# A change to a kernel

A Trainium2 kernel in raw Bass. Each change is traced through the code before it is run; then its result is given, and at the end why.

## The inputs

From the reference program:

~~~python
kernel_name = 'mk_flamingo_gated_d2_seqx_r8_11a623'
~~~

The reference program's inputs, by name, type and shape:

~~~text
x: float32 [16, 128, 128]
ctx_1024: float32 [16, 128, 128]
g_xattn: float32 [2]
g_ffn: float32 [2]
L0_xattn_Wq: float32 [128, 128]
L0_xattn_bq: float32 [128]
L0_xattn_Wk: float32 [128, 128]
L0_xattn_bk: float32 [128]
L0_xattn_Wv: float32 [128, 128]
L0_xattn_bv: float32 [128]
L0_xattn_Wo: float32 [128, 128]
L0_xattn_bo: float32 [128]
L0_ffn_router_w: float32 [128, 8]
L0_ffn_router_b: float32 [8]
L0_ffn_w1: float32 [8, 128, 1024]
L0_ffn_w2: float32 [8, 512, 128]
L1_xattn_w_q: float32 [128, 128]
L1_xattn_w_k: float32 [128, 128]
L1_xattn_w_v: float32 [128, 128]
L1_xattn_w_o: float32 [128, 128]
L1_ffn_W1: float32 [8, 128, 512]
L1_ffn_b1: float32 [8, 512]
L1_ffn_W2: float32 [8, 512, 128]
L1_ffn_b2: float32 [8, 128]
~~~

## The kernel

This version passes the check below. Parts that the changes do not touch are left out, as marked.

~~~python
import numpy as np
import concourse.bass as bass
from concourse import mybir
from contextlib import ExitStack
class Chain:
    def __init__(self, eng, sem):
        self.eng, self.sem, self.k = eng, sem, 0
    def link(self, ins):
        ins.then_inc(self.sem, 1)
        self.k += 1
        self.eng.wait_ge(self.sem, self.k)
def wait(eng, sem, count):
# ... lines 13 to 15 left out
def build(nc, A, out):
    f32, bf16, i32 = mybir.dt.float32, mybir.dt.bfloat16, mybir.dt.int32
    ALU, ACT, AX = mybir.AluOpType, mybir.ActivationFunctionType, mybir.AxisListType.X
    ds = bass.ds
    NB, T, D = A["x"].shape
    H, HD = 16, 8
    NE = A["rw"].shape[1]
# ... lines 23 to 25 left out
    G, GB = 4, NB // 4
    GT = GB * T
    NTOK = NB * T
    KD = NTOK // T - 1
    K = NE + KD
# ... lines 31 to 36 stand in the diff
    EPS = 1e-5
    GUESS, K1, K2 = 0x5F1FFFF9, 0.703952253, 2.38924456
    VSCALE = (0.375 * K1 ** 5) ** -2
    ROUND = 1.5 * 2.0 ** 23
    PARTS = 3
    SK = PARTS * PARTS * HD
# ... lines 43 to 49 stand in the diff
    def sem(name):
        return ctx.enter_context(nc.semaphore(name))
    def bc(ap, at, n):
        shape = list(ap.shape)
        return ap.unsqueeze(at).broadcast_to(shape[:at] + [n] + shape[at:])
    def scratch(name, shape, dt=f32):
        return nc.dram_tensor(name, shape, dt, kind="Internal").ap()
    with ctx:
# ... lines 58 to 63 left out
        bank = [ctx.enter_context(nc.psum_tensor(f"bank{i}", [128, 512], f32)) for i in range(4)]
# ... lines 65 to 70 left out
        ident = sb("ident", [128, 128])
        before = sb("before", [128, 128], bf16)
        onesb = sb("onesb", [128, 128], bf16)
# ... lines 74 to 79 left out
        iota_p = sb("iota_p", [128, T])
        iota_pb = sb("iota_pb", [128, T], bf16)
# ... lines 82 to 88 stand in the diff
        half_gate = sb("half_gate", [128, 1])
        wq0, wk0, wv0, wo0 = (sb(n, [128, 128]) for n in ("wq0", "wk0", "wv0", "wo0"))
# ... lines 91 to 104 left out
        vals = sb("vals", [128, NB, D])
        vpad = sb("vpad", [128, 2, H // 2, 2, 3 * VW])
        qs = sb("qs", [128, 2, H, 2 * T], bf16)
# ... lines 108 to 113 stand in the diff
        mrow = sb("mrow", [SK, 2, T], bf16)
        osb = sb("osb", [128, 2 * T])
        rl = sb("rl", [128, H])
        an = sb("an", [128, D])
# ... lines 118 to 136 left out
        lw = sb("lw", [128, 3, NB, NE])
        oh = sb("oh", [128, NB, NE])
# ... lines 139 to 141 left out
        pre = sb("pre", [128, 4, 4 + NE])
# ... lines 143 to 147 left out
        ohk = sb("ohk", [128, NB, 3, KP], bf16)
        pm = sb("pm", [128, 3, KP])
        mp3 = sb("mp3", [128, PARTS, NB], bf16)
        mprest = sb("mprest", [128, NB])
        ohm = ctx_s[:, :, :].rearrange("p b d -> p (b d)").bitcast(bf16)[:, 0:NB * 3 * KP].rearrange("p (b a k) -> p b a k", a=3, k=KP)
# ... lines 153 to 164 stand in the diff
        b2r = sb("b2r", [128, R, D])
        xt = qs[:, 0, :, :].rearrange("p h t -> p (h t)").bitcast(f32).rearrange("p (r d) -> p r d", r=XR)
# ... lines 167 to 171 left out
        def s(name):
            if name not in S:
                S[name] = sem("s_" + name)
            return S[name]
        PE, DV, AC, SP, PO = [], [], [], [], []
        ch = {}
        def chain(eng, name):
            if name not in ch:
                ch[name] = Chain(eng, s("chain_" + name))
            return ch[name]
# ... lines 182 to 185 left out
        def rstd(eng, c, nth, lo=0, hi=NB):
            me, mo, ve, vo = (st[:, lo:hi, k] for k in (1, 4, 2, 5))
            diff, total, var, y, t, u, mean, nmr = (lnv[:, k, lo:hi] for k in range(8))
# ... lines 189 to 205 left out
            eng.wait_ge(s("rstd"), nth)
        RSTD_A, RSTD_B, RSTD_C0, RSTD_C, RSTD_D = 1, 2, 3, 4, 5
        def norm_dve(eng, b):
            return eng.tensor_scalar(xn[:, b, :], x[:, b, :], MEAN[:, b:b + 1], RSTD[:, b:b + 1], ALU.subtract, ALU.mult)
# ... lines 210 to 216 stand in the diff
                if not mine:
                    continue
                xn_made[name] += G
                def run(eng, mine=mine, name=name, one=one):
                    eng.wait_ge(s("rstd"), nth)
                    for g in range(G):
# ... lines 223 to 229 stand in the diff
            return ready
        def warm(eng, bank_, n):
            for _ in range(n):
                eng.matmul(bank_, onesb[:, :], fill_b[:, :], start=True, stop=True)
        def load_x(eng, g):
            eng.dma_start(x[:, g * GB:(g + 1) * GB, :], A["x"][g * GB:(g + 1) * GB].rearrange("b t d -> t b d")).then_inc(s(f"x_in{g}"), 16)
        def loads_sp(eng):
            for g in range(G // 2):
                load_x(eng, g)
            for n, t in (("wv0", wv0), ("wo0", wo0), ("wq0", wq0), ("wk0", wk0)):
                eng.dma_start(t[:, :], A[n]).then_inc(s("w0"), 16)
            eng.dma_start(bqk[:, 0, :], A["bq"]).then_inc(s("w0"), 16)
            eng.dma_start(bqk[:, 1, :], A["bk"]).then_inc(s("w0"), 16)
            eng.dma_start(bo_row[:, :], A["bo"]).then_inc(s("w0"), 16)
            eng.dma_start(bv_col[:, :], A["bv"]).then_inc(s("w0"), 16)
            for n, t in (("wk1", wk1), ("wv1", wv1), ("wq1", wq1), ("wo1", wo1)):
                eng.dma_start(t[:, :], A[n]).then_inc(s("w1"), 16)
            eng.dma_start(rw[:, :], A["rw"]).then_inc(s("w1"), 16)
            eng.dma_start(rb[:, :], A["rb"].broadcast_to((128, NE))).then_inc(s("w1"), 16)
            eng.dma_start(b2a[:, :], A["b2"]).then_inc(s("w1"), 16)
            eng.dma_start(b2b[0:NE - 1, :], A["b2"][1:NE, :]).then_inc(s("w1"), 16)
            eng.dma_start(b2b[NE - 1:NE, :], A["b2"][0:1, :]).then_inc(s("w1"), 16)
        SP.append(loads_sp)
        def first_weights(wts, which):
            def sp(eng):
                for e in which:
                    eng.dma_start(wring[:, e, 0:wts.shape[2]], wts[e:e + 1].rearrange("a p w -> (a p) w")).then_inc(s(f"w_in{e}"), 16)
            SP.append(sp)
        first_weights(A["wts0"], range(3))
        def loads_act(eng):
            for g in range(G // 2, G):
                load_x(eng, g)
            eng.dma_start(gates[:, :], A["gates"].broadcast_to((128, 4))).then_inc(s("gates"), 16)
            for g in range(G):
                eng.dma_start(ctx_s[:, g * GB:(g + 1) * GB, :], A["ctx"][g * GB:(g + 1) * GB].rearrange("b t d -> t b d")).then_inc(s(f"ctx{g}"), 16)
# ... lines 265 to 267 left out
        def consts(eng):
            eng.memset(onesb[:, :], 1.0)
            eng.memset(fill_b[:, :], 0.0).then_inc(s("fill"), 1)
            eng.memset(ident[:, :], 0.0).then_inc(s("c0"), 1)
            eng.wait_ge(s("c0"), 1)
            eng.affine_select(out=ident[:, :], in_=ident[:, :], compare_op=ALU.not_equal, fill=1.0,
                              base=0, pattern=[[-1, 128]], channel_multiplier=1).then_inc(s("ident"), 1)
# ... lines 275 to 279 left out
            eng.affine_select(out=onehot_b[:, :, :], in_=onehot_b[:, :, :], compare_op=ALU.not_equal, fill=1.0,
                              base=0, pattern=[[1, NB], [-1, NB]], channel_multiplier=0).then_inc(s("onehot"), 1)
# ... lines 282 to 285 left out
            eng.iota(iota_tile[:, :], pattern=[[1, KD]], base=0, channel_multiplier=0, allow_small_or_imprecise_dtypes=True)
            eng.iota(first_of[:, :], pattern=[[-T, NE]], base=T * (NE - 1), channel_multiplier=0, allow_small_or_imprecise_dtypes=True)
            eng.iota(iota_p[:, :], pattern=[[1, T]], base=0, channel_multiplier=0, allow_small_or_imprecise_dtypes=True)
# ... lines 289 to 301 stand in the diff
                eng.affine_select(out=pick[:, :, :], in_=pick[:, :, :], compare_op=ALU.not_equal, fill=1.0,
                                  base=-i * HU, pattern=[[-1, HU], [0, T]], channel_multiplier=1).then_inc(s("c0"), 1)
# ... lines 304 to 310 left out
            eng.tensor_scalar(half_gate[:, :], tg[:, 3:4], 0.5, None, ALU.mult).then_inc(s("half_gate"), 1)
            eng.tensor_tensor(b2a[:, :], b2a[:, :], b2b[:, :], ALU.add).then_inc(s("b2pair"), 1)
            eng.wait_ge(s("half_gate"), 1)
            eng.wait_ge(s("b2pair"), 1)
            eng.tensor_scalar(b2a[:, :], b2a[:, :], half_gate[0:NE, :], None, ALU.mult).then_inc(s("b2pair"), 1)
# ... lines 316 to 319 left out
        def a_stats(eng):
            c = chain(eng, "dve")
            for b in range(NB):
                if b % GB == 0:
                    eng.wait_ge(s(f"x_in{b // GB}"), 16)
# ... lines 325 to 328 left out
        def a_weights(eng):
            eng.wait_ge(s("onehot"), 1)
            eng.tensor_tensor(ohr[:, :, :], onehot_b[:, :, :], bc(RSTD, 2, NB), ALU.mult).then_inc(s("ohr"), 1)
# ... lines 332 to 338 left out
        def a_pe(eng):
            eng.wait_ge(s("fill"), 1)
            warm(eng, bank[7], WARM[0])
            eng.wait_ge(s("ident"), 1)
# ... lines 343 to 359 left out
            eng.transpose(bank[5][:, 0:NB], sums[:, :], ident[0:NB, 0:NB]).then_inc(s("sumsTp"), 1)
# ... lines 361 to 366 left out
            eng.wait_ge(s("ctxT"), G)
# ... lines 368 to 469 left out
        def ctxmix_act(eng):
            for g in range(G):
# ... lines 472 to 474 left out
                eng.activation(gt[:, g % 2, :], bank[4 + g % 2], ACT.Copy).then_inc(s("gt"), 1)
# ... lines 476 to 496 left out
        def floor_div(eng, c, dst, tmp, src, n, more=0):
            c.link(eng.tensor_scalar(tmp, src, 1.0 / n, (more + 0.5) / n - 0.5, ALU.mult, ALU.add))
            nearest(eng, c, dst, tmp)
        def values():
            def v_pe(eng):
                for g in range(G):
                    eng.wait_ge(s("xbT"), G)
# ... lines 504 to 509 left out
                eng.wait_ge(s("v"), G)
            PE.append(v_pe)
            def v_act(eng):
                for g in range(G):
                    eng.wait_ge(s("vproj"), g + 1)
                    eng.activation(vals[:, g * GB:(g + 1) * GB, :],
                                   bank[g % 2].rearrange("p (b d) -> p b d", b=GB), ACT.Copy).then_inc(s("v"), 1)
            AC.append(v_act)
        def row_out(eng, tag, g, half, src):
            v = rows_d[tag].rearrange("(b t) (w d) -> w t b d", t=T, w=2)[half]
            eng.dma_start(v[:, g * GB:(g + 1) * GB, :], src[:, g * GB:(g + 1) * GB, :]).then_inc(s("rows_" + tag), 16)
# ... lines 521 to 525 left out
        def rank_pe(nth):
            def pe(eng):
                eng.wait_ge(s("oh"), nth)
                eng.matmul(bank[3][:, 0:(NB + 1) * NE], before[:, :], ohb[:, :, :].rearrange("p b e -> p (b e)"), start=True, stop=False)
# ... lines 530 to 535 stand in the diff
            def sp(eng):
                for g in range(G):
# ... lines 538 to 540 left out
        def route_b(xn_ready):
            rank_pe(1)
            values()
            def dve(eng):
                c = chain(eng, "dve")
                eng.wait_ge(s("rank"), 1)
# ... lines 547 to 550 left out
                rank = bank[3][:, 0:NB * NE].rearrange("p (b e) -> p b e", e=NE)
# ... lines 552 to 554 left out
                c.link(eng.tensor_tensor(lw[:, 2, :, :], lw[:, 1, :, :], oh[:, :, :], ALU.mult))
                c.link(eng.reduce_sum(r16[:, 6, :], lw[:, 2, :, :], AX))
                c.link(eng.scalar_tensor_tensor(r16[:, 0, :], r16[:, 3, :], float(T), r16[:, 6, :], ALU.mult, ALU.add))
# ... lines 558 to 564 stand in the diff
                c.link(eng.reduce_sum(te_r[:, 0, :], te_f[:, :, :], AX))
                c.link(eng.tensor_scalar(te_r[:, 1, :], te_r[:, 0, :], float(NE - 1), None, ALU.min))
# ... lines 567 to 573 left out
                eng.tensor_copy(te_i[:, 1, :], te_r[:, 2, :]).then_inc(s("te"), 1)
                c.link(eng.tensor_scalar(inv[:, 1, :], inv[:, 0, :], -1.0, 1.0, ALU.mult, ALU.add))
# ... lines 576 to 588 stand in the diff
                    i = eng.matmul(bank[4][:, 0:3 * KP], ohp[:, b, :], ohk[:, b, :, :].rearrange("p a k -> p (a k)"),
# ... lines 590 to 592 left out
            PE.append(pe2)
            xn_out("b", xn_ready)
        def route_d(xn_ready):
# ... lines 596 to 653 stand in the diff
                    i = eng.matmul(bank[4][:, 0:2 * KT].rearrange("p (a k) -> p a k", a=2), ohp[:, b, :], ohk[:, b, 1:3, 0:KT],
# ... lines 655 to 672 stand in the diff
                self.x, self.first, self.last, self.bank = k % XR, k == 0, k == K - 1, k % 2
            def plus(self, d):
                return Tile(self.k + d)
        def tiles(step):
            def run(eng):
# ... lines 678 to 682 left out
        def b_pe(eng):
# ... lines 684 to 698 left out
            logits(G - 1).then_inc(s("logit"), 1)
        PE.append(b_pe)
        def b_act(eng):
            for g in range(G):
                eng.wait_ge(s("xbTp"), g + 1)
                eng.wait_ge(s("gtp"), G)
                eng.activation(big[:, g * GB:(g + 1) * GB, :], bank[g % 2].rearrange("p (b t) -> p b t", b=GB), ACT.Copy)\
                   .then_inc(s("xbT"), 1)
            eng.wait_ge(s("shifted"), 1)
            eng.activation(lw[:, 1, :, :], lw[:, 0, :, :], ACT.Exp).then_inc(s("lexp"), 1)
        AC.append(b_act)
        def b_dve(eng):
# ... lines 711 to 714 left out
            eng.tensor_tensor(lw[:, 0, :, :], logit[:, :, :], bc(r16[:, 1, :], 2, NE), ALU.subtract).then_inc(s("shifted"), 1)
# ... lines 716 to 720 left out
            eng.tensor_tensor(ohb[:, 0:NB, :], bc(iota_e[:, :], 1, NB), bc(r16[:, 3, :], 2, NE), ALU.is_equal).then_inc(s("oh"), 1)
# ... lines 722 to 729 left out
        def experts_b(wts, meanwhile):
# ... lines 731 to 738 left out
            def fetch(eng, slot, e):
                eng.dma_start(wring[:, slot, 0:W0], wts[e].rearrange("a p w -> (a p) w")).then_inc(w_in[slot], 16)
            def weights(eng, t):
# ... lines 742 to 745 left out
                slot, use = ring(t)
# ... lines 747 to 755 left out
            def up(eng, t):
                slot, use = ring(t)
                wait(eng, n["xT"], t.k + 1)
                wait(eng, n["act"], t.k - 1)
                wait(eng, w_in[slot], (use + 1) * 16)
                P = (pairA, pairB)[t.bank]
                for f in range(2 * C0):
                    g_, o = divmod(f, C0)
                    i = eng.matmul(P[:, g_, o * T:(o + 1) * T], wring[:, slot, f * 128:(f + 1) * 128], xtT[:, t.bank, :],
                                   start=True, stop=True)
                i.then_inc(n["h"], 1)
            def down(eng, t):
                slot, use = ring(t)
# ... lines 769 to 849 left out
            def pool(eng):
                eng.wait_ge(s("gather"), 1)
                eng.wait_ge(s("rows_b"), 16 * 2 * G)
                for k in range(FIRST):
                    gather(eng, Tile(k))
                gate_parts(eng)
                for k in range(FIRST, AHEAD):
                    gather(eng, Tile(k))
                eng.wait_ge(s("scatter"), 1)
                for k in range(K):
                    if k + AHEAD < K:
                        gather(eng, Tile(k + AHEAD))
                    scatter(eng, Tile(k))
            PO.append(pool)
            def sp_back(eng):
                for r in range(R):
# ... lines 866 to 874 stand in the diff
            b2_in = [s(f"b2_in{i}") for i in range(R)]
# ... lines 876 to 880 left out
            def row_in(t):
# ... lines 882 to 892 stand in the diff
            SP.append(sp)
            def turn_over(eng, t):
# ... lines 895 to 902 stand in the diff
                wait(eng, n["half"], i - 1)
                wait(eng, *weights_in(i))
                P = (pairA, pairB)[i % 2]
                for f in range(C1):
                    g_, o = divmod(f, C1 // 2)
                    j = eng.matmul(P[:, g_, o * T:(o + 1) * T], wring[:, i % RW, f * 128:(f + 1) * 128],
                                   xT_all[:, ds(tau, 1), :].rearrange("p a t -> p (a t)"), start=True, stop=True)
                j.then_inc(n["h"], 1)
            def down(eng, i):
# ... lines 912 to 914 left out
                for c_ in range(C1):
                    o = F1 + C1 + c_ * D
                    j = eng.matmul(bank[1 + i % 2][:, 0:D], act[:, i % 2, c_, :], wring[:, i % RW, o:o + D],
                                   start=(c_ == 0), stop=(c_ == C1 - 1))
# ... lines 919 to 930 stand in the diff
                        down(eng, i - 1)
                down(eng, NI - 1)
            PE.append(pe)
# ... lines 934 to 951 left out
                j.then_inc(n["act"], 1)
# ... lines 953 to 960 stand in the diff
                wait(eng, s("xb2"), (i - NE + 3) // 2)
                eng.scalar_tensor_tensor(kept, bank[1 + i % 2][:, 0:D], gate[:, i:i + 1], kept, ALU.mult, ALU.add).then_inc(n["y"], 1)
            def add_b2(eng, t):
                wait(eng, n["y"], last_job(t) - 1)
# ... lines 965 to 983 stand in the diff
                                       in_offset=bass.IndirectOffsetOnAxis(ap=inv_i[:, 0, t:t + 1], axis=0)).then_inc(xt_in[t % XR], 16)
            def gather_b2(eng, t):
                eng.indirect_dma_start(out=b2r[:, t % R, :], out_offset=None, in_=b2pair_d,
                                       in_offset=bass.IndirectOffsetOnAxis(ap=b2_i[:, t:t + 1], axis=0)).then_inc(b2_in[t % R], 16)
            def scatter(eng, t):
                wait(eng, n["y"], last_job(t) + 1)
                wait(eng, s("xb2"), t + 1)
                eng.indirect_dma_start(out=out.rearrange("b t d -> (b t) d"), out_offset=bass.IndirectOffsetOnAxis(ap=inv_i[:, 0, t:t + 1], axis=0),
                                       in_=xs[:, t, D:2 * D], in_offset=None).then_inc(s("y_out_d"), 16)
            def pool(eng):
                eng.wait_ge(s("gather"), 2)
                eng.wait_ge(s("rows_d"), 16 * 2 * G)
                for t in range(XR):
                    gather(eng, t)
                eng.wait_ge(s("b2_i"), 1)
                for t in range(R):
                    gather_b2(eng, t)
                for t in range(TT):
                    scatter(eng, t)
                    if t + XR < TT:
                        gather(eng, t + XR)
                    if t + R < TT:
                        gather_b2(eng, t + R)
# ... lines 1007 to 1016 left out
        def early_keys(eng):
            eng.wait_ge(s("kparts_d"), 16 * 2 * G)
# ... lines 1019 to 1028 left out
        def ready_c(eng, k):
            if k < 2:
                eng.wait_ge(s("xnD"), xn_before["D"] + k + 1)
                eng.wait_ge(s("xnA"), xn_before["A"] + k + 1)
            else:
                eng.wait_ge(s("xnA"), xn_before["A"] + 2 + 2 * (k - 1))
# ... lines 1035 to 1058 left out
        def q_copy(eng, k):
            b, n = CHUNKS[k]
            eng.wait_ge(s("xcTp"), k + 1)
            eng.activation(big[:, b:b + n, :].rearrange("p b t -> p (b t)"), t_bank(k)[:, 0:n * T], ACT.Copy).then_inc(s("xcT"), 1)
        def q_first(eng, k):
            g, mine, w = cols(k)
            eng.wait_ge(s("qproj"), k + 1)
            eng.activation(parts[:, g, 0, mine], p_bank(k)[:, 0:w], ACT.Copy, scale=QS).then_inc(s("q1"), 1)
# ... lines 1067 to 1077 left out
        def q_third(eng, k):
            g, mine, w = cols(k)
# ... lines 1080 to 1086 stand in the diff
                q_product(eng, k)
            warm(eng, bank[7], WARM[5])
        PE.append(q_pe)
# ... lines 1090 to 1101 left out
        def q_pool(eng):
# ... lines 1103 to 1105 left out
            for b in (6, 7, 10, 11, 14, 15):
                norm_dve(eng, b).then_inc(s("xnP"), 1)
        PO.append(q_pool)
# ... lines 1109 to 1115 stand in the diff
            c.link(take(0))
            rstd(eng, c, RSTD_C0, 0, GB)
            norm_dve(eng, 0).then_inc(s("xnD"), 1)
            norm_dve(eng, 2).then_inc(s("xnD"), 1)
# ... lines 1120 to 1142 left out
        def units(step):
            def run(eng):
# ... lines 1145 to 1173 left out
        def x3_out(eng):
            for g in range(G):
                eng.wait_ge(s("x3"), (g + 1) * GB)
# ... lines 1177 to 1240 left out
        def c_act(eng):
            def step(eng, at):
# ... lines 1243 to 1254 left out
                if at.on(1):
                    wait(eng, s("mT"), at.unit(0))
                    wait(eng, s("ST"), at.unit(2))
                    eng.activation(mrow[:, at.half(1), :], mTp, ACT.Copy).then_inc(s("mrow"), 1)
                if at.u % 2 == 1 and late < NCH:
                    q_copy(eng, late)
                if at.u % 2 == 1 and at.on(7):
                    wait(eng, s("anTp"), at.batch(5))
                    wait(eng, s("proj"), at.batch(7))
                    eng.activation(anT[:, :], bank[3][:, 0:T], ACT.Copy).then_inc(s("anT"), 1)
            units(step)(eng)
        AC.append(c_act)
        def c_dve(eng):
            def step(eng, at):
                if at.on(0):
                    wait(eng, s("S"), at.unit(0) + 1)
                    wait(eng, s("mparts"), at.unit(1))
                    eng.reduce_max(maxi[:, at.half(0), :], pairA[:, :, :].rearrange("p a (h t) -> p (a h) t", t=T), AX).then_inc(s("mx"), 1)
# ... lines 1273 to 1286 left out
                if at.u % 2 == 0 and at.on(8):
                    wait(eng, s("proj"), at.batch(6))
                    xb = x[:, at.batch(8):at.batch(8) + 1, :].rearrange("p a d -> p (a d)")
                    eng.tensor_tensor(xb, bank[3][:, T:T + D], xb, ALU.add).then_inc(s("x3"), 1)
# ... lines 1291 to 1295 left out
        def c_pool(eng):
            c = chain(eng, "pool")
            eng.wait_ge(s("v"), G)
            def step(eng, at):
                if at.on(0):
# ... lines 1301 to 1308 left out
                    eng.tensor_tensor(mp[:, 2, :], rest, mp[:, 1, :], ALU.subtract).then_inc(s("mparts"), 1)
# ... lines 1310 to 1320 left out
        PO.append(c_pool)
        def d_rstd(eng):
# ... lines 1323 to 1329 stand in the diff
            first = ohr[:, :, 0:2]
            c.link(eng.tensor_tensor(first, x[:, :, 0:2], bc(MEAN, 2, 2), ALU.subtract))
            c.link(eng.tensor_tensor(first, first, bc(RSTD, 2, 2), ALU.mult))
# ... lines 1333 to 1336 left out
            c.link(eng.tensor_tensor(up, c_, b_, ALU.is_gt))
            c.link(eng.tensor_tensor(c_, c_, up, ALU.subtract))
            c.link(eng.scalar_tensor_tensor(e_, d_, -1.0, c_, ALU.add, ALU.mult))
# ... lines 1340 to 1349 stand in the diff
           L0_xattn_Wo, L0_xattn_bo, L0_ffn_router_w, L0_ffn_router_b, L0_ffn_w1, L0_ffn_w2, L1_xattn_w_q, L1_xattn_w_k,
# ... lines 1351 to 1379 left out
~~~

## The check

Each version is built for the chip and then run in the instruction-level simulator with its race detector on. The run must end, and the outputs must be finite and agree with the reference within bounds. A version can fail by a data race, a semaphore race, a deadlock, NaN or inf, wrong values, a read of memory that it has not written, or a refusal by the build. The simulator fills memory that was never written with NaN and refuses most reads of bytes that still belong to an earlier tile. The race detector takes semaphore waits and drains, with what follows from them, as order. Queue order serves between TensorE's matmuls and transposes, except in the row-tile case below; on another engine it does not order a compute instruction's write after an earlier compute instruction's read, whatever the distance. It also counts as data races, when nothing orders them, two engines on one PSUM bank and 32-partition quadrant, reads included; two matmuls from different row tiles of one tiling mode into one bank and quadrant; and two Pool instructions in which different Q7 cores both read or both write the same 16 partitions, the cores being counted from each operand's start partition. A wait on an engine's compute instruction covers its earlier compute instructions. Most reads of SBUF or PSUM bytes last written under another tensor's name are refused, padding included.

## Change 1, to the kernel above

~~~diff
--- before.py
+++ after.py
@@ -31,6 +31,8 @@
     KP = K + 1
     TT = NTOK // T
     NI = 2 * TT + NE - 1
+    NJ = NI + 1
+    BLOCK = 8
     R = 4
     RW = 2 * R
     XR, AHEAD, FIRST = 8, 6, 4
@@ -43,7 +45,7 @@
     HU = H // 2
     NU = 2 * NB
     VW = 16
-    WARM = (20, 22, 30, 10, 10, 14, 2, 14)
+    WARM = (20, 22, 30, 10, 10, 14, 2, 3, 2, 4)
     ctx = ExitStack()
     def sb(name, shape, dt=f32):
         return ctx.enter_context(nc.sbuf_tensor(name, shape, dt))
@@ -82,7 +84,8 @@
         place_b = sb("place_b", [128, NB], bf16)
         part = sb("part", [128, 1])
         spare = sb("spare", [128, KP])
-        first_slot = sb("first_slot", [128, TT])
+        edge = sb("edge", [128, 2])
+        two_of = sb("two_of", [128, 2])
         slot_of = sb("slot_of", [128, TT])
         gates = sb("gates", [128, 4])
         tg = sb("tg", [128, 4])
@@ -108,6 +111,9 @@
         ks = sb("ks", [SK, 2, H, 2 * T], bf16)
         prob = sb("prob", [128, 2, HU, T])
         maxi = sb("maxi", [128, 2, HU])
+        less_h = sb("less_h", [128, NB, NE + 1])
+        less_f = sb("less_f", [128, NE + 1])
+        less_s = sb("less_s", [128, NE + 1], bf16)
         zeros = sb("zeros", [128, HU])
         mrest = sb("mrest", [128, 2, HU])
         mparts = sb("mparts", [128, 2, SK], bf16)
@@ -153,12 +159,14 @@
         inv = sb("inv", [128, 4, KP])
         inv_i = sb("inv_i", [128, 2, KP], i32)
         ends = sb("ends", [128, 4, NE])
-        over = sb("over", [128, 3, TT, NE])
-        shifted = sb("shifted", [128, 2, TT + 1])
-        t16 = sb("t16", [128, 5, TT])
-        begun = vals[:, :, :].rearrange("p b d -> p (b d)")[:, 0:2 * NI * TT].rearrange("p (a i t) -> p a i t", a=2, t=TT)
-        job = sb("job", [128, 6, NI])
-        job_i = sb("job_i", [1, 2, NI], i32)
+        over = sb("over", [TT, 3, 2, NE])
+        seg_at = sb("seg_at", [128, TT, NE])
+        seg = sb("seg", [128, TT])
+        of_tile = sb("of_tile", [TT, 6])
+        begun = sb("begun", [TT, 3, NJ])
+        job = sb("job", [128, 5, NJ])
+        job_i = sb("job_i", [1, 2, NJ], i32)
+        segT = sb("segT", [TT, T])
         b2_i = sb("b2_i", [128, TT], i32)
         xs = qs[:, :, :, :].rearrange("p a h t -> p (a h t)").bitcast(f32).rearrange("p (r d) -> p r d", r=TT)
         wring = sb("wring", [128, RW, W0])
@@ -210,7 +218,7 @@
         def norm_act(eng, b):
             return eng.activation(xn[:, b, :], x[:, b, :], ACT.Identity, bias=NMR[:, b:b + 1], scale=RSTD[:, b:b + 1])
         xn_made = {name: 0 for name in "DAP"}
-        def normalise(nth, who):
+        def normalise(nth, who, own=True):
             before_ = dict(xn_made)
             for queue, name, one in ((DV, "D", norm_dve), (AC, "A", norm_act), (PO, "P", norm_dve)):
                 mine = [j for j in range(GB) if who[j] == name]
@@ -223,7 +231,8 @@
                         for j in mine:
                             i = one(eng, g * GB + j)
                         i.then_inc(s(f"xn{name}"), 1)
-                queue.append(run)
+                if own or name != "D":
+                    queue.append(run)
             def ready(eng, g):
                 for name in sorted(set(who)):
                     eng.wait_ge(s(f"xn{name}"), before_[name] + g + 1)
@@ -289,13 +298,15 @@
             eng.iota(iota_pb[:, :], pattern=[[1, T]], base=0, channel_multiplier=0, allow_small_or_imprecise_dtypes=True)
             eng.iota(part[:, :], pattern=[[0, 1]], base=0, channel_multiplier=1, allow_small_or_imprecise_dtypes=True)
             eng.iota(spare[:, :], pattern=[[T, KP]], base=NTOK, channel_multiplier=1, allow_small_or_imprecise_dtypes=True)
-            eng.iota(first_slot[:, :], pattern=[[T, TT]], base=0, channel_multiplier=0, allow_small_or_imprecise_dtypes=True)
+            eng.iota(edge[:, :], pattern=[[T, 2]], base=0, channel_multiplier=T, allow_small_or_imprecise_dtypes=True)
+            eng.iota(two_of[:, :], pattern=[[2, 2]], base=0, channel_multiplier=2, allow_small_or_imprecise_dtypes=True)
             eng.iota(slot_of[:, :], pattern=[[T, TT]], base=0, channel_multiplier=1, allow_small_or_imprecise_dtypes=True)
-            eng.memset(shifted[:, :, :], 0.0)
             eng.memset(ohb[:, :, :], 0.0)
             eng.memset(pre[:, :, :], 0.0)
             eng.memset(band[:, :], 0.0).then_inc(s("c0"), 1)
             eng.wait_ge(s("c0"), 3)
+            eng.affine_select(out=two_of[:, 1:2], in_=two_of[:, 1:2], compare_op=ALU.not_equal, fill=1000.0,
+                              base=1 - TT, pattern=[[0, 1]], channel_multiplier=1)
             eng.affine_select(out=before[:, :], in_=before[:, :], compare_op=ALU.is_gt, fill=0.0,
                               base=0, pattern=[[1, 128]], channel_multiplier=-1)
             for i in range(PARTS):
@@ -530,6 +541,11 @@
                 for b in range(NB):
                     i = eng.matmul(bank[3][:, (b + 1) * NE:(NB + 1) * NE].rearrange("p (b e) -> p b e", e=NE), onesb[:, :],
                                    bc(ohb[:, b, :], 1, NB - b), start=False, stop=(b == NB - 1))
+                if nth == 2:
+                    eng.wait_ge(s("less"), 1)
+                    eng.matmul(bank[2][:, 0:NE], onesb[:, :], less_s[:, 1:1 + NE], start=True, stop=True)
+                    i = eng.matmul(bank[3][:, 0:NB * NE].rearrange("p (b e) -> p b e", e=NE), onesb[:, :],
+                                   bc(less_s[:, 0:NE], 1, NB), start=False, stop=True, skip_group_check=True)
                 i.then_inc(s("rank"), 1)
             PE.append(pe)
         def xn_out(tag, xn_ready):
@@ -558,7 +574,10 @@
                 slot, q, tile = (r16[:, k, :] for k in (0, 6, 7))
                 floor_div(eng, c, tile, q, slot, T)
                 eng.tensor_tensor(ohk[:, :, 0, :], bc(iota_p[:, 0:KP], 1, NB), bc(tile, 2, KP), ALU.is_equal).then_inc(s("tile"), 1)
-                c.link(eng.scalar_tensor_tensor(place_b[:, :], tile, -float(T), slot, ALU.mult, ALU.add))
+                eng.scalar_tensor_tensor(place_b[:, :], tile, -float(T), slot, ALU.mult, ALU.add).then_inc(s("tile"), 1)
+                eng.wait_ge(s("tile"), 1)
+                eng.tensor_tensor(ohk[:, :, 2, :], ohk[:, :, 0, :], bc(iota_pb[:, 0:NB], 2, KP), ALU.mult).then_inc(s("hotb"), 1)
+                eng.wait_ge(s("tile"), 2)
                 for half in (slice(0, NB // 2), slice(NB // 2, NB)):
                     eng.tensor_tensor(ohp[:, half, :], bc(iota_pb[:, :], 1, NB // 2), bc(place_b[:, half], 2, T), ALU.is_equal).then_inc(s("hot"), 1)
                 c.link(eng.tensor_tensor(te_f[:, :, :], bc(pre[0:1, 3, 4:4 + NE], 1, KD), bc(iota_tile[:, :], 2, NE), ALU.is_le))
@@ -576,13 +595,13 @@
                 c.link(eng.tensor_tensor(inv[:, 2, :], inv[:, 1, :], spare[:, :], ALU.mult))
                 eng.tensor_tensor(inv_i[:, 1, :], inv[:, 3, :], inv[:, 2, :], ALU.add).then_inc(s("scatter"), 1)
             DV.append(dve)
-            def pool(eng):
+            def act(eng):
                 eng.wait_ge(s("tile"), 1)
-                eng.tensor_tensor(ohk[:, :, 1, :], ohk[:, :, 0, :], bc(part[:, 0:1].broadcast_to((128, KP)), 1, NB), ALU.mult)
-                eng.tensor_tensor(ohk[:, :, 2, :], ohk[:, :, 0, :], bc(iota_pb[:, 0:NB], 2, KP), ALU.mult).then_inc(s("hotk"), 1)
-            PO.append(pool)
+                eng.activation(ohk[:, :, 1, :], ohk[:, :, 0, :], ACT.Copy, scale=part[:, 0:1]).then_inc(s("hotk"), 1)
+            AC.append(act)
             def pe2(eng):
                 eng.wait_ge(s("hotk"), 1)
+                eng.wait_ge(s("hotb"), 1)
                 for b in range(NB):
                     if b % (NB // 2) == 0:
                         eng.wait_ge(s("hot"), 1 + b // (NB // 2))
@@ -596,58 +615,65 @@
             rank_pe(2)
             KT = TT
             end, grown, whole, over_by = (ends[:, k, :] for k in range(4))
-            crossed, base, first, jump, seg = (t16[:, k, :] for k in range(5))
-            tau, lift, expert, wrap, of_seg, gate = (job[:, k, :] for k in range(6))
+            base, crossed, first, back = of_tile[:, 0:2], of_tile[:, 2:4], of_tile[:, 4:5], of_tile[:, 5:6]
+            expert, wrap, away, low, gate = (job[:, k, :] for k in range(5))
+            at_tile, at_back, segTp, of_job = bank[3][0:1, 0:NJ], bank[3][0:1, 64:64 + NJ], bank[3][0:TT, 128:128 + T], bank[3][:, 256:256 + NJ]
             def dve(eng):
                 c = chain(eng, "dve")
                 eng.wait_ge(s("rank"), 2)
-                c.link(eng.tensor_copy(pre[:, 0, 4:4 + NE], bank[3][:, NB * NE:(NB + 1) * NE]))
-                for n, d in enumerate((1, 2, 4)):
-                    c.link(eng.tensor_tensor(pre[:, n + 1, 4:4 + NE], pre[:, n, 4:4 + NE], pre[:, n, 4 - d:4 + NE - d], ALU.add))
                 rank = bank[3][:, 0:NB * NE].rearrange("p (b e) -> p b e", e=NE)
-                c.link(eng.tensor_tensor(lw[:, 1, :, :], rank, bc(pre[:, 3, 3:3 + NE], 1, NB), ALU.add))
-                c.link(eng.tensor_tensor(lw[:, 2, :, :], lw[:, 1, :, :], oh[:, :, :], ALU.mult))
+                c.link(eng.tensor_tensor(lw[:, 2, :, :], rank, oh[:, :, :], ALU.mult))
                 slot, q, tile = (r16[:, k, :] for k in (0, 6, 7))
                 c.link(eng.reduce_sum(slot, lw[:, 2, :, :], AX))
                 floor_div(eng, c, tile, q, slot, T)
                 eng.tensor_tensor(ohk[:, :, 0, 0:KT], bc(iota_p[:, 0:KT], 1, NB), bc(tile, 2, KT), ALU.is_equal).then_inc(s("tile"), 1)
-                c.link(eng.scalar_tensor_tensor(place_b[:, :], tile, -float(T), slot, ALU.mult, ALU.add))
+                eng.scalar_tensor_tensor(place_b[:, :], tile, -float(T), slot, ALU.mult, ALU.add).then_inc(s("tile"), 1)
+                eng.wait_ge(s("tile"), 3)
+                eng.tensor_tensor(ohk[:, :, 2, 0:KT], ohk[:, :, 0, 0:KT], bc(iota_pb[:, 0:NB], 2, KT), ALU.mult).then_inc(s("hotb"), 1)
+                eng.wait_ge(s("tile"), 4)
                 for half in (slice(0, NB // 2), slice(NB // 2, NB)):
                     eng.tensor_tensor(ohp[:, half, :], bc(iota_pb[:, :], 1, NB // 2), bc(place_b[:, half], 2, T), ALU.is_equal).then_inc(s("hot"), 1)
                 total = pre[:, 3, 4:4 + NE]
-                c.link(eng.tensor_scalar(end, total, 1.0, None, ALU.max))
+                eng.tensor_copy(total, bank[2][:, 0:NE])
+                c.link(eng.tensor_scalar(end, bank[2][:, 0:NE], 1.0, None, ALU.max))
                 floor_div(eng, c, whole, grown, end, T)
                 c.link(eng.scalar_tensor_tensor(over_by, whole, -float(T), end, ALU.mult, ALU.add))
-                c.link(eng.tensor_tensor(over[:, 0, :, :], bc(first_slot[:, :], 2, NE), bc(end, 1, TT), ALU.is_gt))
+                c.link(eng.tensor_tensor(over[:, 0, :, :], bc(edge[0:TT, :], 2, NE), bc(end[0:TT, :], 1, 2), ALU.is_gt))
                 eng.wait_ge(s("inv"), 2)
                 c.link(eng.tensor_copy(inv[:, 0:2, 0:KT], bank[4][:, 0:2 * KT].rearrange("p (a k) -> p a k", a=2)))
                 eng.scalar_tensor_tensor(inv_i[:, 0, 0:KT], inv[:, 1, 0:KT], float(T), inv[:, 0, 0:KT], ALU.mult, ALU.add).then_inc(s("gather"), 1)
-                eng.tensor_tensor(over[:, 2, :, :], bc(first_slot[:, :], 2, NE), bc(end, 1, TT), ALU.is_ge)
-                c.link(eng.scalar_tensor_tensor(over[:, 1, :, :], bc(over_by, 1, TT), 0.0, over[:, 0, :, :], ALU.is_gt, ALU.mult))
+                eng.tensor_tensor(over[:, 2, :, :], bc(edge[0:TT, :], 2, NE), bc(end[0:TT, :], 1, 2), ALU.is_ge)
+                c.link(eng.scalar_tensor_tensor(over[:, 1, :, :], bc(over_by[0:TT, :], 1, 2), 0.0, over[:, 0, :, :], ALU.is_gt, ALU.mult))
                 c.link(eng.reduce_sum(crossed, over[:, 1, :, :], AX))
-                eng.reduce_sum(first, over[:, 2, :, :], AX)
-                c.link(eng.scalar_tensor_tensor(base, first_slot[:, :], 2.0 / T, crossed, ALU.mult, ALU.add))
-                c.link(eng.tensor_tensor(shifted[:, 0, 1:1 + TT], first, base, ALU.subtract))
-                eng.tensor_tensor(jump, shifted[:, 0, 1:1 + TT], shifted[:, 0, 0:TT], ALU.subtract)
-                c.link(eng.tensor_tensor(begun[:, 0, :, :], bc(iota_p[:, 0:NI], 2, TT), bc(base, 1, NI), ALU.is_ge))
-                eng.reduce_sum(tau, begun[:, 0, :, :], AX)
-                c.link(eng.tensor_tensor(begun[:, 1, :, :], begun[:, 0, :, :], bc(jump, 1, NI), ALU.mult))
-                c.link(eng.reduce_sum(lift, begun[:, 1, :, :], AX))
-                c.link(eng.tensor_tensor(expert, lift, iota_p[:, 0:NI], ALU.add))
-                c.link(eng.tensor_scalar(wrap, expert, float(NE), -float(NE), ALU.is_ge, ALU.mult))
-                eng.tensor_scalar(job_i[:, 0, :], tau[0:1, :], -1.0, None, ALU.add)
+                eng.reduce_sum(first, over[:, 2, 0:1, :], AX)
+                c.link(eng.tensor_tensor(base, two_of[0:TT, :], crossed, ALU.add))
+                eng.tensor_tensor(back, first, base[:, 0:1], ALU.subtract)
+                c.link(eng.tensor_tensor(begun[:, 0:2, :], bc(iota_p[0:TT, 0:NJ], 1, 2), bc(base, 2, NJ), ALU.is_ge))
+                eng.tensor_tensor(begun[:, 2, :], begun[:, 0, :], begun[:, 1, :], ALU.subtract).then_inc(s("job_made"), 1)
+                eng.tensor_tensor(seg_at[:, :, :], bc(slot_of[:, :], 2, NE), bc(total, 1, TT), ALU.is_ge)
+                eng.wait_ge(s("job_sums"), 1)
+                c.link(eng.tensor_tensor(expert[0:1, :], at_back, iota_p[0:1, 0:NJ], ALU.add))
+                eng.tensor_copy(job_i[:, 0, :], at_tile)
+                c.link(eng.tensor_scalar(wrap[0:1, :], expert[0:1, :], float(NE), -float(NE), ALU.is_ge, ALU.mult))
                 eng.tensor_tensor(job_i[:, 1, :], expert[0:1, :], wrap[0:1, :], ALU.add).then_inc(s("te"), 1)
-                c.link(eng.tensor_tensor(over[:, 0, :, :], bc(slot_of[:, :], 2, NE), bc(total, 1, TT), ALU.is_ge))
-                c.link(eng.reduce_sum(shifted[:, 1, 1:1 + TT], over[:, 0, :, :], AX))
-                eng.tensor_copy(b2_i[:, :], shifted[:, 1, 1:1 + TT]).then_inc(s("b2_i"), 1)
+                eng.reduce_sum(seg[:, :], seg_at[:, :, :], AX).then_inc(s("job_made"), 1)
+                eng.wait_ge(s("job_made"), 2)
+                eng.tensor_copy(b2_i[:, :], seg[:, :]).then_inc(s("b2_i"), 1)
+                eng.wait_ge(s("job_sums"), 2)
+                eng.tensor_scalar(segT[:, :], segTp, back, None, ALU.subtract).then_inc(s("job_made"), 1)
+                eng.wait_ge(s("job_sums"), 3)
+                c.link(eng.tensor_tensor(away, of_job, iota_p[:, 0:NJ], ALU.subtract))
+                eng.tensor_scalar(low, away, -1.0, half_gate[:, 0:1], ALU.is_ge, ALU.mult)
+                c.link(eng.tensor_scalar(wrap, away, 0.0, None, ALU.is_le))
+                c.link(eng.tensor_tensor(gate, low, wrap, ALU.mult))
             DV.append(dve)
-            def pool(eng):
-                eng.wait_ge(s("tile"), 2)
-                eng.tensor_tensor(ohk[:, :, 1, 0:KT], ohk[:, :, 0, 0:KT], bc(part[:, 0:1].broadcast_to((128, KT)), 1, NB), ALU.mult)
-                eng.tensor_tensor(ohk[:, :, 2, 0:KT], ohk[:, :, 0, 0:KT], bc(iota_pb[:, 0:NB], 2, KT), ALU.mult).then_inc(s("hotk"), 1)
-            PO.append(pool)
+            def act(eng):
+                eng.wait_ge(s("tile"), 3)
+                eng.activation(ohk[:, :, 1, 0:KT], ohk[:, :, 0, 0:KT], ACT.Copy, scale=part[:, 0:1]).then_inc(s("hotk"), 1)
+            AC.append(act)
             def pe2(eng):
                 eng.wait_ge(s("hotk"), 2)
+                eng.wait_ge(s("hotb"), 2)
                 for b in range(NB):
                     if b % (NB // 2) == 0:
                         eng.wait_ge(s("hot"), 3 + b // (NB // 2))
@@ -655,18 +681,18 @@
                                    start=(b == 0), stop=(b == NB - 1))
                 i.then_inc(s("inv"), 1)
                 warm(eng, bank[5], WARM[7])
+                eng.wait_ge(s("job_made"), 1)
+                eng.matmul(at_tile, part[0:TT, :], begun[:, 2, :], start=True, stop=True)
+                eng.matmul(at_back, back, begun[:, 2, :], start=True, stop=True).then_inc(s("job_sums"), 1)
+                warm(eng, bank[5], WARM[8])
+                eng.wait_ge(s("job_made"), 2)
+                eng.transpose(segTp, seg[:, :], ident[:, :]).then_inc(s("job_sums"), 1)
+                eng.wait_ge(s("job_made"), 3)
+                eng.matmul(of_job, segT[:, :], begun[:, 2, :], start=True, stop=True).then_inc(s("job_sums"), 1)
+                warm(eng, bank[5], WARM[9])
             PE.append(pe2)
             xn_out("d", xn_ready)
-            def member_gates(eng):
-                c = chain(eng, "dve")
-                c.link(eng.tensor_tensor(seg, shifted[:, 1, 1:1 + TT], shifted[:, 1, 0:TT], ALU.subtract))
-                c.link(eng.tensor_tensor(begun[:, 1, :, :], begun[:, 0, :, :], bc(seg, 1, NI), ALU.mult))
-                c.link(eng.reduce_sum(of_seg, begun[:, 1, :, :], AX))
-                c.link(eng.tensor_tensor(lift, of_seg, expert, ALU.subtract))
-                eng.tensor_scalar(wrap, lift, -1.0, half_gate[:, 0:1], ALU.is_ge, ALU.mult)
-                c.link(eng.tensor_scalar(tau, lift, 0.0, None, ALU.is_le))
-                c.link(eng.tensor_tensor(gate, tau, wrap, ALU.mult))
-            return gate, member_gates
+            return gate
         class Tile:
             def __init__(self, k):
                 self.k, self.r, self.turn = k, k % R, k // R
@@ -866,9 +892,9 @@
                     eng.wait_ge(y_out[r], 16 * ((K - r + R - 1) // R))
                 v = back_d[0:NTOK, :].rearrange("(b t) d -> t b d", t=T)
                 for g in range(G):
-                    eng.dma_start(x[:, g * GB:(g + 1) * GB, :], v[:, g * GB:(g + 1) * GB, :]).then_inc(s(f"back{g}"), 16)
+                    eng.dma_start(x[:, g * GB:(g + 1) * GB, :], v[:, g * GB:(g + 1) * GB, :]).then_inc(s(f"x_in{g}"), 16)
             SP.append(sp_back)
-        def experts_d(wts, gate, member_gates):
+        def experts_d(wts, gate):
             n = {k: s(f"{k}_d") for k in ("xTp", "xT", "h", "half", "act", "yp", "y")}
             xt_in = [s(f"xt_in{i}") for i in range(XR)]
             w_in = [s(f"w_in{i}") for i in range(RW)]
@@ -882,11 +908,18 @@
                 return xt_in[t % XR], 16 * (t // XR + 1 + len(range(t % XR, K, XR)))
             def weights_in(i):
                 return w_in[i % RW], 16 * (w_before[i % RW] + i // RW + 1)
+            def job_block(engine, row, k):
+                _, values = nc.values_load_multi_w_load_instructions(
+                    job_i[0:1, row, k * BLOCK:(k + 1) * BLOCK], engines=(engine,), min_val=0, max_val=(TT, NE)[row] - 1,
+                    skip_runtime_bounds_check_because="counts of 2048 tokens bound tiles and experts, and the pad job is never used")
+                return list(values)
             def sp(eng):
                 eng.wait_ge(s("b2pair_d"), 16)
                 eng.wait_ge(s("te"), 2)
                 for i in range(2, NI):
-                    e = eng.value_load(job_i[0:1, 1, i:i + 1], min_val=0, max_val=NE - 1)
+                    if i == 2 or i % BLOCK == 0:
+                        experts_ = job_block(mybir.EngineType.SP, 1, i // BLOCK)
+                    e = experts_[i % BLOCK]
                     wait(eng, n["yp"], i - RW + 1)
                     eng.dma_start(wring[:, i % RW, 0:W1], wts[ds(e, 1)].rearrange("a p w -> (a p) w")).then_inc(w_in[i % RW], 16)
                 eng.wait_ge(s("y_out_d"), 16 * TT)
@@ -895,8 +928,6 @@
                 wait(eng, n["xT"], t - 1)
                 wait(eng, *row_in(t))
                 eng.transpose(bank[0][:, t % 2 * T:(t % 2 + 1) * T], xs[:, t, 0:D], ident[:, :]).then_inc(n["xTp"], 1)
-            def tile_of(eng, i):
-                return eng.value_load(job_i[0:1, 0, i:i + 1], min_val=0, max_val=TT - 1)
             def up(eng, i, tau):
                 wait(eng, n["xT"], min(i // 2 + 1, TT))
                 wait(eng, n["act"], i - 1)
@@ -919,12 +950,12 @@
                 j.then_inc(n["yp"], 1)
             def pe(eng):
                 eng.wait_ge(s("te"), 2)
-                tau = tile_of(eng, 0)
+                job_tiles = job_block(mybir.EngineType.PE, 0, 0)
                 turn_over(eng, 0)
                 for i in range(NI):
-                    up(eng, i, tau)
-                    if i + 1 < NI:
-                        tau = tile_of(eng, i + 1)
+                    up(eng, i, job_tiles[i])
+                    if i % BLOCK == BLOCK // 2 and i + BLOCK // 2 < NI:
+                        job_tiles += job_block(mybir.EngineType.PE, 0, i // BLOCK + 1)
                     if i % 2 == 0 and i // 2 + 1 < TT:
                         turn_over(eng, i // 2 + 1)
                     if i >= 1:
@@ -953,8 +984,7 @@
             def xT(eng, t):
                 wait(eng, n["xTp"], t + 1)
                 eng.tensor_copy(xT_all[:, t, :], bank[0][:, t % 2 * T:(t % 2 + 1) * T]).then_inc(n["xT"], 1)
-            def add_job(eng, i):
-                tau = tile_of(eng, i)
+            def add_job(eng, i, tau):
                 kept = xs[:, ds(tau, 1), D:2 * D].rearrange("p a d -> p (a d)")
                 wait(eng, n["yp"], i + 1)
                 wait(eng, n["y"], i)
@@ -965,19 +995,21 @@
                 wait(eng, b2_in[t % R], 16 * (t // R + 1))
                 eng.tensor_tensor(xs[:, t, D:2 * D], xs[:, t, D:2 * D], b2r[:, t % R, :], ALU.add).then_inc(s("xb2"), 1)
             def dve(eng):
+                eng.wait_ge(s("te"), 2)
+                job_tiles = job_block(mybir.EngineType.DVE, 0, 0)
                 xT(eng, 0)
                 for i in range(NI):
                     relu_dve(eng, i)
                     if i % 2 == 0 and i // 2 + 1 < TT:
                         xT(eng, i // 2 + 1)
-                    if i == 0:
-                        member_gates(eng)
-                    else:
-                        add_job(eng, i - 1)
+                    if i >= 1:
+                        add_job(eng, i - 1, job_tiles[i - 1])
+                    if i % BLOCK == BLOCK // 2 and i + BLOCK // 2 < NI:
+                        job_tiles += job_block(mybir.EngineType.DVE, 0, i // BLOCK + 1)
                     t = (i - BEFORE_OUT + 1) // 2
                     if i == last_job(t) - 1 and t >= 0:
                         add_b2(eng, t)
-                add_job(eng, NI - 1)
+                add_job(eng, NI - 1, job_tiles[NI - 1])
             DV.append(dve)
             def gather(eng, t):
                 eng.indirect_dma_start(out=xs[:, t, :], out_offset=None, in_=rows_d["d"],
@@ -1080,7 +1112,7 @@
             eng.wait_ge(s("q2"), k + 1)
             eng.tensor_tensor(parts[:, g, 2, mine], res[:, k % 2, 0:w], parts[:, g, 1, mine], ALU.subtract).then_inc(s("qp"), 1)
         def q_pe(eng):
-            eng.wait_ge(s("back0"), 16)
+            eng.wait_ge(s("x_in0"), 32)
             warm(eng, bank[7], WARM[4])
             for k in range(EARLY):
                 q_transposes(eng, k)
@@ -1109,7 +1141,7 @@
         def q_dve(eng):
             c = chain(eng, "dve")
             def take(g):
-                eng.wait_ge(s(f"back{g}"), 16)
+                eng.wait_ge(s(f"x_in{g}"), 32)
                 for j in range(GB):
                     i = stats(eng, slice(g * GB + j, g * GB + j + 1))
                 return i
@@ -1323,7 +1355,7 @@
             eng.wait_ge(s("st_d"), NB)
             rstd(eng, chain(eng, "dve"), RSTD_D)
         DV.append(d_rstd)
-        ready_d = normalise(RSTD_D, "AAAP")
+        ready_d = normalise(RSTD_D, "AAAD", own=False)
         def d_dve(eng):
             c = chain(eng, "dve")
             a_, b_, c_, d_, e_, up = (r16[:, k, :] for k in range(6))
@@ -1340,10 +1372,15 @@
             floor_div(eng, c, c_, b_, e_, NE)
             c.link(eng.scalar_tensor_tensor(d_, c_, -float(NE), e_, ALU.mult, ALU.add))
             eng.tensor_tensor(ohb[:, 0:NB, :], bc(iota_e[:, :], 1, NB), bc(d_, 2, NE), ALU.is_equal).then_inc(s("oh"), 1)
+            c.link(eng.tensor_tensor(less_h[:, :, :], bc(iota_p[:, 0:NE + 1], 1, NB), bc(d_, 2, NE + 1), ALU.is_gt))
+            c.link(eng.tensor_reduce(less_f[:, :], less_h[:, :, :].rearrange("p b e -> p e b"), AX, ALU.add))
+            eng.tensor_copy(less_s[:, :], less_f[:, :]).then_inc(s("less"), 1)
             c.link(eng.tensor_tensor(oh[:, :, :], bc(iota_e[:, :], 1, NB), bc(d_, 2, NE), ALU.is_equal))
+            for g in range(G):
+                norm_dve(eng, g * GB + GB - 1).then_inc(s("xnD"), 1)
         DV.append(d_dve)
-        gate_d, member_gates = route_d(ready_d)
-        experts_d(A["wts1"], gate_d, member_gates)
+        gate_d = route_d(ready_d)
+        experts_d(A["wts1"], gate_d)
         emit()
 _OUT = (16, 128, 128)
 def kernel(x, ctx_1024, g_xattn, g_ffn, L0_xattn_Wq, L0_xattn_bq, L0_xattn_Wk, L0_xattn_bk, L0_xattn_Wv, L0_xattn_bv,
~~~

### Trace

1. The diff in order.
- Sizes: NJ = NI + 1, BLOCK = 8, WARM with ten entries.
- Buffers: `edge`, `two_of`, `less_h/f/s`, small `over`, `seg_at`, `seg`, `of_tile`, `begun`, `job`, `job_i`, `segT`. `begun` leaves the `vals` alias; `shifted`, `t16` and `first_slot` go.
- `normalise` gains `own`.
- Pool constants: two new iotas and an affine_select.
- `rank_pe(2)` adds matmuls into banks 2 and 3, after `less`.
- Both routes: the Pool product moves to ACT (`hotk`) and DVE (`hotb`); `place_b` now counts on `tile`.
- Route d: job tables made with PE matmuls in bank 3, semaphores `job_made` and `job_sums`.
- `back{g}` becomes `x_in{g}`, waited at 32.
- Jobs are loaded in blocks of eight.
- The fourth xn of each group moves from Pool to DVE.

2. Sizes. The shifts 1, 2, 4 over `pre` fit NE = 8; NB = 16, T = 128, TT = 16. NI = 32 + 8 - 1 = 39, NJ = 40 = 5 blocks of 8. Bank 3 columns: 0:40, 64:104, 128:256, 256:296, all inside 512. New buffers add about 2 KiB per partition, and the old `over`, `shifted` and `t16` return about the same. Space closes.

3. Pool constants. `edge[p,j]` = 128(p+j) and `two_of[p,j]` = 2(p+j). The affine_select on column 1 tests p + 1 - 16 != 0, so only p = 15 becomes 1000. Is its input finished? The wait `c0` at 3 follows memsets issued after the iota, and covers it. The removed `shifted` memset carried no increment, so c0 counts hold. Later Pool increments cover both tiles before DVE's route d.

4. `tile` counts. Route b gives 1 (ohk row 0) and 2 (place_b); route d gives 3 and 4. ACT waits 1 and 3, DVE waits 1, 2 and 3, 4. All increments come from DVE in order. PE waits `hotk` and `hotb` at 1, then 2. Does ACT block first? `values()` queues `v_act` ahead of `act`; PE runs `v_pe` ahead of `pe2`, so neither waits backwards. ACT writes row 1 while DVE writes row 2: disjoint bytes, and row 0 is only read. ACTIVATE takes a `[128,1]` scale, as the Trainium skill's ScalarE page states; 0..127 is exact in bf16.

5. `less`. `less_h[p,b,e]` = e > d, for e = 0..8; summing b gives at most 16, exact in bf16. Each step is linked, and the copy carries `less`. In PE, onesb times `less_s[:,1:9]` gives inclusive totals, and `less_s[:,0:8]` gives exclusive offsets for every b. The latter uses start=False. Are bits set there? The Trainium skill's PSUM page says `first_mm` clears only its own bank; bank 3's start=True matmul set columns 0:136, and the bank 2 start does not touch them. So the offsets accumulate. `rank` 2 sits on the last matmul and covers bank 2. The argument order of `tensor_reduce(..., AX, ALU.add)` is not settled by a printed line.

6. Bank 2 owners. DVE reads `bank[2][:,0:8]` into `total` and `end` before `te` 2; PE's `down(1)` writes bank 2 after waiting `te` 2. The earlier phase's readers precede `oh` 2, which DVE issues after every x3 stage. The unlinked copy to `total` is covered by the next link.

7. Job table arithmetic. For tile t, `over` gives crossed at edges t and t+1, and base = 2t + crossed(t); for t = 15 the upper base is at least 1000. `begun[:,2]` is one for jobs in [base(t), base(t+1)). Job 0: base(0) = 0, tile 0. Middle and last: job 38 falls in tile 15. at_tile = sum of t times one-hot; at_back picks first - base, so expert = first + i - base, and wrap subtracts 8 from 8 up. This matches the removed cumulative jump. The operands are fp32 small integers over 16 contraction partitions.

8. Ordering of bank 3. PE writes at_tile and at_back after `job_made` 1, which DVE issues after its rank reads. DVE reads both after `job_sums` 1. Can the transpose collide with those reads? It waits `job_made` 2, carried by the later `reduce_sum(seg)`, whose completion covers the two reads. DVE reads segTp after `job_sums` 2, then gives 3; of_job is written after that and read after `job_sums` 3. In between PE only warms bank 5. The start of at_back clears bits and not data, so at_tile survives.

9. Unlinked writes. `back` is covered by the link on begun 0:2 and by `job_made` 1; `first` by the link on `base`; `seg_at` by the link on `expert`; `job_i` row 0 by `te`. `wrap` is rewritten after the wait on `job_made` 2, which covers its reader. `low` is covered by the next link. Only row 0 of `expert` is written and only row 0 is read.

10. Gates. segT[t,p] = seg[p,t] - back[t]; of_job - i = seg - first + base - i = seg - expert, the old lift before wrapping. The conditions >= -1 and <= 0 are kept, times half_gate. `gate` is linked before `add_job(0)`.

11. Blocks. PE and DVE load block 0, then at i = 4, 12, 20, 28 blocks 1 to 4; i = 36 fails 40 < 39. Index 38 exists before use. SP loads at i = 2 (block 0), 8, 16, 24, 32. The pad entry 39 is loaded, and its expert may fall outside the range, but no DMA or slice takes it. All three engines wait `te` 2.

12. `x_in{g}`. The first 16 come from the load, the next from sp_back after all `y_out`. Can the second meet a wait for 16? `a_stats` finished long before those scatters could exist. Waits at 32 therefore need both, and the two increments are ordered.

13. xn in route d. "AAAD", own=False adds G to xn_made["D"], and d_dve gives four `xnD` increments for b = 3, 7, 11, 15. The wait base before_["D"] must include phase C's two increments at b = 0 and 2; the line that adds them is left out. It cannot be read, though the same bookkeeping was needed for A and P before. MEAN and RSTD are final after the wait inside rstd. Earlier PE reads of xn precede x3, which DVE has passed. The DVE norms wait on nothing, so no cycle forms.

14. Weighing. No printed line leads to a failure. The riskiest new access is the bank 3 reuse, closed by `job_made` 2 on the `seg` reduction after both row reads. What remains open is the hidden xnD count and the builder's view of the new call forms. The forecast is a pass.

Verdict before the run: it passes the check (chance of passing: 78 in 100).

### Result

The version passed the check. It also gave the right result on a Trainium2 chip.

## Why change 1 passed

A near version failed with a data race:

~~~text
PsumBankConflict: PSUM bank conflict (core 0): DVE READ(bank2) and the earlier PE WRITE(bank2) both use PSUM bank 2, partitions 0-31, and nothing orders them: the earlier instruction is PE instruction #1743 and engine DVE is only synchronized with PE instructions through #1742.
Prior Instruction I-2371 :  PE Matmult out=[dt.float32@bank2_set:[[512, 128], [1, 8]]] in=[dt.bfloat16@less_s_set+1:[[9, 128], [1, 8]], dt.bfloat16@onesb_set:[[128, 128], [1, 128]]] start_tensor_calc=True stop_tensor_calc=True tile_size=(128, 128) tile_position=(0, 0) 
Current Instruction I-4268 : DVE TensorCopy out=[dt.float32@pre_set+40:[[48, 128], [1, 8]]] in=[dt.float32@bank2_set:[[512, 128], [1, 8]]] 
~~~

From that version to this one:

~~~diff
--- before.py
+++ after.py
@@ -544,7 +544,7 @@
                 if nth == 2:
                     eng.wait_ge(s("less"), 1)
+                    eng.matmul(bank[2][:, 0:NE], onesb[:, :], less_s[:, 1:1 + NE], start=True, stop=True)
                     i = eng.matmul(bank[3][:, 0:NB * NE].rearrange("p (b e) -> p b e", e=NE), onesb[:, :],
                                    bc(less_s[:, 0:NE], 1, NB), start=False, stop=True, skip_group_check=True)
-                    eng.matmul(bank[2][:, 0:NE], onesb[:, :], less_s[:, 1:1 + NE], start=True, stop=True)
                 i.then_inc(s("rank"), 1)
             PE.append(pe)
~~~

A place that a near version did break is the new sum in bank 2. In `rank_pe(2)`, `less_s[:, 1:1 + NE]` is multiplied into `bank[2][:, 0:NE]`. DVE later reads it in `eng.tensor_copy(total, bank[2][:, 0:NE])` and in the `ALU.max` that makes `end`. The only printed wait by which DVE is ordered after this matmul is `eng.wait_ge(s("rank"), 2)`; the `tile` and chain waits before the reads count DVE's own instructions. Its increment, `i.then_inc(s("rank"), 1)`, sits on the bank 3 matmul bound to `i`.

Here the bank 2 matmul is issued before that one, so the increment covers both. This is the check's rule that a wait on an engine's compute instruction covers its earlier compute instructions. The Trainium skill's TensorE page likewise says that matmuls complete in program order.

The near version issued the bank 2 matmul after `i`, with no increment of its own. Its message names exactly this pair: PE #1743 reads `less_s_set+1` and writes bank 2. The DVE TensorCopy writes `pre_set+40`, which is `pre[:, 3, 4:4 + NE]`. DVE was synchronized only through #1742.

Bank 3's reuse holds by `job_made` and `job_sums`. The exclusive offsets accumulate because the start in bank 2 leaves bank 3's written bits alone (PSUM page).

The trace in hindsight. The forecast was right. Step 5 decided the case: "`rank` 2 sits on the last matmul and covers bank 2", which is the very order that the near version lacked. Step 14 instead named bank 3's reuse as the riskiest access; the near run shows bank 2 as a place that did break. The pass settles step 5's doubt about the argument order of `tensor_reduce`, step 13's hidden base count of `xnD`, and the builder's acceptance of the block loads. Step 6 on the earlier bank 2 readers, and step 13 on the earlier readers of `xn` and the `xnD` base, rested on left-out lines.

To carry over. When a change adds a matmul into another PSUM bank beside one that carries the semaphore increment, check that the new matmul is issued at or before the incrementing one, and find the reader's wait that depends on it.
